# A change to a kernel

A Trainium2 kernel in raw Bass. Each change is traced through the code before it is run; then its result is given, and at the end why.

## The inputs

From the reference program:

~~~python
kernel_name = 'mk_macaron_d1_jaxref_r8_7181f5'
~~~

The reference program's inputs, by name, type and shape:

~~~text
L0_attn_x: float32 [8, 512, 128]
L0_attn_W_q: float32 [128, 128]
L0_attn_W_k: float32 [128, 128]
L0_attn_W_v: float32 [128, 128]
L0_attn_W_o: float32 [128, 128]
L0_ffn_ln1_g: float32 [128]
L0_ffn_ln1_b: float32 [128]
L0_ffn_Wqkv: float32 [128, 384]
L0_ffn_bqkv: float32 [384]
L0_ffn_Wo: float32 [128, 128]
L0_ffn_bo: float32 [128]
L0_ffn_ln2_g: float32 [128]
L0_ffn_ln2_b: float32 [128]
L0_ffn_gate_w: float32 [128, 8]
L0_ffn_W1: float32 [8, 128, 512]
L0_ffn_b1: float32 [8, 512]
L0_ffn_W2: float32 [8, 512, 128]
L0_ffn_b2: float32 [8, 128]
L0_ffn_rW1: float32 [128, 512]
L0_ffn_rb1: float32 [512]
L0_ffn_rW2: float32 [512, 128]
L0_ffn_rb2: float32 [128]
L0_ffn_coef_w: float32 [128, 2]
L0_ffn_coef_b: float32 [2]
~~~

## The kernel

This version passes the check below. Parts that the changes do not touch are left out, as marked.

~~~python
from contextlib import ExitStack
import concourse.bass as bass
from concourse import mybir
F32 = mybir.dt.float32
BF16 = mybir.dt.bfloat16
I32 = mybir.dt.int32
U32 = mybir.dt.uint32
ALU = mybir.AluOpType
ACT = mybir.ActivationFunctionType
AX = mybir.AxisListType
P = 128
BATCH, SEQ, D = 8, 512, 128
HEADS, DH = 16, 8
TOKENS = BATCH * SEQ
TILES = TOKENS // P
# ... lines 16 to 29 left out
SLOTS = TOKENS // ROWS + EXPERTS - 1
# ... lines 31 to 44 left out
class Core:
    def __init__(self, nc, ctx, args):
        def sb(name, shape, dt=F32):
            return ctx.enter_context(nc.sbuf_tensor(name, shape, dt))
        self.nc, self.a = nc, args
        self.x_tok = sb("x_tok", [P, TILES, D])
        self.y_tok = sb("y_tok", [P, TILES, D])
        self.x_feat = sb("x_feat", [P, TOKENS])
        self.q_stack = [sb(f"q_stack{i}", [P, HEADS, SEQ], BF16) for i in range(2)]
        self.k_stack = [sb(f"k_stack{i}", [P, HEADS, SEQ], BF16) for i in range(2)]
        self.v_sb = [sb(f"v{i}", [P, TPB, HEADS, VW]) for i in range(2)]
        self.maxes = sb("maxes", [P, HEADS * TPB])
        self.ident = sb("ident", [P, P])
        self.w_qkv = sb("w_qkv", [P, 3 * D])
        self.b_qk = sb("b_qk", [P, 2])
        self.b_v = sb("b_v", [P, D])
        self.w_o = sb("w_o", [P, D])
        self.b_o = sb("b_o", [P, D])
        self.ln = sb("ln", [P, 4])
        self.a_w = sb("a_w", [P, 6, D])
        self.res = sb("res", [P, PACK])
        self.gate_w = sb("gate_w", [P, EXPERTS + 2])
        self.gate_b = sb("gate_b", [P, EXPERTS + 2])
        self.marks = sb("marks", [P, 2, P])
        self.before_ones = sb("before_ones", [P, P], BF16)
        self.all_ones = sb("all_ones", [P, P], BF16)
        self.rank = sb("rank", [P, EXPERTS])
        self.up_to = sb("up_to", [P, EXPERTS, EXPERTS])
        self.row_marks = sb("row_marks", [P, TOKENS // ROWS])
        self.slot_marks = sb("slot_marks", [1, SLOTS])
        def dram(name, shape, dt):
            return nc.dram_tensor(name, shape, dt).ap()
        self.sems = []
        self.zero = sb("zero", [P, ROWS // P, D + 1])
        self.ln_loaded = self.sem("ln_loaded")
        self.x_loaded = [self.sem(f"x_loaded{c}") for c in range(CHUNKS)]
        self.rows_zeroed = self.sem("rows_zeroed")
        self.q_dram = dram("q_dram", [BATCH, HEADS, DH, PARTS, SEQ], BF16)
        self.k_dram = dram("k_dram", [BATCH, HEADS, DH, PARTS, SEQ], BF16)
        self.v_dram = dram("v_dram", [BATCH, P, TPB * HEADS * VW], F32)
        self.o_dram = dram("o_dram", [P, TPB * SEQ], F32)
        self.d_dram = dram("d_dram", [HEADS, SEQ], F32)
        self.sorted_dram = [dram(f"sorted_dram{i}", [SLOTS * ROWS, D + 1], F32) for i in range(2)]
        self.done_dram = dram("done_dram", [TOKENS, D], F32)
    def sem(self, name):
        self.sems.append(self.nc.alloc_semaphore(name))
        return self.sems[-1]
    def end_layer(self):
        self.nc.clear_and_free_semaphores(self.sems)
        self.nc.all_engine_barrier()
        self.sems = []
def setup(k):
    nc, a = k.nc, k.a
    with ExitStack() as ctx:
        filled, zeroed = k.sem("filled"), k.sem("zeroed")
        block = ctx.enter_context(nc.Block())
        @block.sync
        def _(sp):
            tokens = a["x"].rearrange("b (t p) d -> p (b t) d", p=P)
            for c, s in enumerate(k.x_loaded):
                chunk = slice(c * TILES // CHUNKS, (c + 1) * TILES // CHUNKS)
                sp.dma_start(k.x_tok[:, chunk, :], tokens[:, chunk, :]).then_inc(s, 16)
                if c == 0:
                    sp.dma_start(k.ln[:], a["ln"]).then_inc(k.ln_loaded, 16)
        @block.gpsimd
        def _(pool):
            pool.memset(k.ident[:], 0.0).then_inc(filled, 1)
            pool.wait_ge(filled, 1)
            pool.affine_select(out=k.ident[:], in_=k.ident[:], compare_op=ALU.not_equal, fill=1.0,
                               base=0, pattern=[[-1, P]], channel_multiplier=1).then_inc(filled, 1)
            pool.wait_ge(filled, 2)
        @block.vector
        def _(dve):
# ... lines 118 to 123 stand in the diff
    loads = [
        (k.w_qkv[:], a["w_qkv"]), (k.b_qk[:], a["b_qk"]), (k.b_v[:], a["b_v"]),
        (k.w_o[:], a["w_o"]), (k.b_o[:], a["b_o"]), (k.a_w[:], a["a_w"].rearrange("w i o -> i w o")),
        (k.gate_w[:, 0:EXPERTS], a["gate_w"]), (k.gate_w[:, EXPERTS:], a["coef_w"]),
        (k.res[:], a["mlp"][EXPERTS]), (k.gate_b[:], a["gate_b"]), (k.rank[:], a["rank"]),
        (k.up_to[:], a["up_to"]), (k.row_marks[:], a["row_marks"]), (k.slot_marks[:], a["slot_marks"]),
    ]
    for dst, src in loads:
        sp.dma_start(dst, src).then_inc(loaded, 16)
    for rows in k.sorted_dram:
# ... lines 134 to 154 stand in the diff
        n_st = len(stages)
        stats = sb("stats", [P, n_st * C, TC, 6])
        total, apart, var, sd, r, t, shift = (
            sb(n, [P, n_st * C, TC]) for n in ("total", "apart", "var", "sd", "r", "t", "shift"))
        extra, step, varied, rooted, ready, applied, applied_too, turned, gated, *moved = (
            k.sem(f"{name}_{n}")
            for n in ("extra", "step", "varied", "rooted", "ready", "applied", "applied_too", "turned",
                      "gated", "moved0", "moved1"))
# ... lines 163 to 169 stand in the diff
            jobs = [(0, 0), (0, 1), (0, 2), (1, 0), (0, 3), (1, 1), (1, 2), (1, 3)]
        last_of = {c: j for j, (s, c) in enumerate(jobs) if s == n_st - 1}
        first_of = {c: j for j, (s, c) in enumerate(jobs) if s == 0}
        def when_moved(eng, b):
            eng.wait_ge(moved[b % 2], b // 2 + 1)
        def when_applied(eng, j):
            eng.wait_ge(applied, j + 1)
            if ACT_TILES < TC:
                eng.wait_ge(applied_too, j + 1)
        if first:
            @block.sync
            def _(sp):
                load_weights(k, loaded, marks_loaded, sp)
        @block.gpsimd
        def _(pool):
            if first:
                for i in range(2):
                    clear_stacks(k, i, extra, pool)
                return
            for j, (s, c) in enumerate(jobs):
                src, dst = stages[s]
                pool.wait_ge(ready, j + 1)
                for i in range(ACT_TILES, TC):
                    last = pool.tensor_scalar(dst[:, c * TC + i, 0:D], src[:, c * TC + i, :],
                                              r[:, j, i:i + 1], shift[:, j, i:i + 1], ALU.mult, ALU.add)
                last.then_inc(applied_too, 1)
        def gate_logits(pe, c):
            for b in range(c * BC, (c + 1) * BC):
                when_moved(pe, b)
                for t in range(b * TPB, (b + 1) * TPB):
                    last = pe.matmul(ps_gate[:, t * GATE:(t + 1) * GATE], k.x_feat[:, t * P:(t + 1) * P],
                                     k.gate_w[:], start=True, stop=True)
                last.then_inc(gated, 1)
        @block.tensor
        def _(pe):
            src = stages[-1][1]
            for c in range(C):
                when_applied(pe, last_of[c])
                for b in range(c * BC, (c + 1) * BC):
                    if b >= RING:
                        when_moved(pe, b - RING)
                    for i in range(TPB):
                        last = pe.transpose(ps[:, b % RING, i * P:(i + 1) * P], src[:, b * TPB + i, 0:D],
                                            k.ident[:])
                    last.then_inc(turned, 1)
                if ps_gate is not None and c >= 1:
                    gate_logits(pe, c - 1)
            if ps_gate is not None:
                gate_logits(pe, C - 1)
                pe.wait_ge(gated, BATCH)
        @block.scalar
        def _(act):
            def apply(j):
                s, c = jobs[j]
                src, dst = stages[s]
                act.wait_ge(ready, j + 1)
                for i in range(ACT_TILES):
                    last = act.activation(dst[:, c * TC + i, 0:D], src[:, c * TC + i, :], ACT.Identity,
                                          scale=r[:, j, i:i + 1], bias=shift[:, j, i:i + 1])
                last.then_inc(applied, 1)
            def to_features(b):
                act.wait_ge(turned, b + 1)
                act.activation(k.x_feat[:, b * SEQ:(b + 1) * SEQ], ps[:, b % RING],
                               ACT.Identity, scale=gain, bias=bias).then_inc(moved[0], 1)
            if first:
                act.wait_ge(k.ln_loaded, 16)
            for j in range(len(jobs)):
                act.wait_ge(varied, j + 1)
                act.activation(sd[:, j], var[:, j], ACT.Sqrt).then_inc(rooted, 1)
                if j >= 1:
                    apply(j - 1)
                    if j >= 2 and jobs[j - 2][0] == n_st - 1:
# ... lines 242 to 245 left out
        @block.vector
        def _(dve):
# ... lines 248 to 251 left out
                ins.then_inc(step, 1)
                return n
            def after(count):
                dve.wait_ge(step, count)
            def statistics(j):
                s, c = jobs[j]
                src = stages[s][0]
                if s > 0:
                    when_applied(dve, first_of[c])
                elif first:
                    dve.wait_ge(k.x_loaded[c], 16)
                for i in range(TC):
                    last = done(dve.bn_stats(stats[:, j, i, :], src[:, c * TC + i, :]))
                return last
            def roots(j):
                new, old = j < len(jobs), j >= 1
                p = j - 1
                if new:
                    even, odd = stats[:, j, :, 1], stats[:, j, :, 4]
                    after(statistics(j))
                    a1 = done(dve.tensor_tensor(apart[:, j], even, odd, ALU.subtract))
                    a2 = done(dve.tensor_tensor(var[:, j], stats[:, j, :, 2], stats[:, j, :, 5], ALU.add))
                    a3 = done(dve.tensor_tensor(total[:, j], even, odd, ALU.add))
                if old:
                    dve.wait_ge(varied, p + 1)
                    dve.wait_ge(rooted, p + 1)
                    b1 = done(dve.reciprocal(r[:, p], sd[:, p]))
                if new:
                    after(a1)
                    a1 = done(dve.tensor_tensor(apart[:, j], apart[:, j], apart[:, j], ALU.mult))
                if old:
                    after(b1)
                    b1 = done(dve.tensor_tensor(t[:, p], r[:, p], r[:, p], ALU.mult))
                if new:
                    after(max(a1, a2))
                    a1 = done(dve.scalar_tensor_tensor(
                        out=var[:, j], in0=apart[:, j], scalar=float(D // 4), in1=var[:, j],
                        op0=ALU.mult, op1=ALU.add))
                if old:
                    after(b1)
                    b1 = done(dve.tensor_tensor(t[:, p], t[:, p], var[:, p], ALU.mult))
                if new:
                    after(a1)
                    dve.tensor_scalar(var[:, j], var[:, j], 1.0 / D, EPS, ALU.mult, ALU.add
                                      ).then_inc(varied, 1)
                if old:
                    after(b1)
                    b1 = done(dve.tensor_scalar(t[:, p], t[:, p], -0.5, 1.5, ALU.mult, ALU.add))
                    after(b1)
                    b1 = done(dve.tensor_tensor(r[:, p], r[:, p], t[:, p], ALU.mult))
                    after(b1)
                    dve.scalar_tensor_tensor(out=shift[:, p], in0=total[:, p], scalar=-0.5,
                                             in1=r[:, p], op0=ALU.mult, op1=ALU.mult
                                             ).then_inc(ready, 1)
            def to_features(b):
                dve.wait_ge(turned, b + 1)
                dve.tensor_scalar(k.x_feat[:, b * SEQ:(b + 1) * SEQ], ps[:, b % RING],
                                  gain, bias, ALU.mult, ALU.add).then_inc(moved[1], 1)
            if first:
                dve.wait_ge(k.ln_loaded, 16)
            for j in range(len(jobs)):
                roots(j)
                if j >= 3 and jobs[j - 3][0] == n_st - 1:
                    to_features(jobs[j - 3][1] * BC + 1)
            roots(len(jobs))
            late = [c for c in range(C) if last_of[c] > len(jobs) - 4]
            for c in late:
                to_features(c * BC + 1)
            when_moved(dve, BATCH - 2)
            when_moved(dve, BATCH - 1)
            if first:
                dve.wait_ge(marks_loaded, 16)
# ... lines 324 to 333 stand in the diff
        def sb(n, shape, dt=F32):
# ... lines 335 to 341 stand in the diff
        part = sb("part", [P, SLOTS, PARTS, SEQ], BF16)
        v_out = sb("v_out", [P, 2, TPB, HEADS, VW])
        projected, taken, whole, first, less1, second, *third = map(sem, (
            "projected", "taken", "whole", "first", "less1", "second", "third0", "third1"))
        v_done, v_moved, v_ones = map(sem, ("v_done", "v_moved", "v_ones"))
        stored = [sem(f"stored{i}") for i in range(SLOTS)]
        v_stored = [sem(f"v_stored{i}") for i in range(2)]
        if rope:
# ... lines 350 to 356 stand in the diff
            return rope and n % 2 == 1
        def when_split(eng, n):
            if rope:
                eng.wait_ge(third[n % 2], n // 2 + 1)
            else:
                eng.wait_ge(third[0], n + 1)
        def third_part(eng, n):
            eng.wait_ge(less1, n + 1)
            eng.wait_ge(second, n + 1)
            eng.tensor_tensor(part[:, n % SLOTS, 2, :], rest[:, n % SLOTS], part[:, n % SLOTS, 1, :],
                              ALU.subtract).then_inc(third[by_vector(n)], 1)
        @block.sync
        def _(sp):
            if rope:
                sp.dma_start(table[:], k.a["rope"].rearrange("s p t -> p s t")).then_inc(t_loaded, 16)
            for n, (b, s) in enumerate(items):
                when_split(sp, n)
                sp.dma_start((k.q_dram, k.k_dram)[s][b].rearrange("h d i t -> (h d) i t"),
                             part[:, n % SLOTS]).then_inc(stored[n % SLOTS], 16)
                if s == 1:
                    sp.wait_ge(v_moved, b + 1)
                    sp.dma_start(k.v_dram[b], v_out[:, b % 2].rearrange("p t h w -> p (t h w)")
                                 ).then_inc(v_stored[b % 2], 16)
                if n == SLOTS + 1:
                    sp.wait_ge(stored[0], 16)
                    sp.wait_ge(stored[1], 16)
# ... lines 383 to 390 stand in the diff
                    pe.matmul(ps[:, n % RING, 0], k.a_w[:, 2 * s, :], x, start=True, stop=True)
                    pe.matmul(ps[:, n % RING, 1], k.a_w[:, 2 * s + 1, :], x, start=True,
                              stop=True).then_inc(projected, 1)
                else:
                    pe.matmul(ps[:, n % RING, 0], k.w_qkv[:, s * D:(s + 1) * D], x, start=True,
                              stop=True).then_inc(projected, 1)
                if s == 0:
                    if b >= 2:
                        pe.wait_ge(v_moved, b - 1)
                    for t in range(TPB):
                        last = pe.matmul(ps_v[:, b % 2, t * P:(t + 1) * P], x[:, t * P:(t + 1) * P],
                                         k.a_w[:, 4, :] if rope else k.w_qkv[:, 2 * D:],
                                         start=True, stop=True)
                    last.then_inc(v_done, 1)
        def v_slot(eng, b):
            eng.wait_ge(v_done, b + 1)
            eng.wait_ge(v_ones, 1)
            if b >= 2:
                eng.wait_ge(v_stored[b % 2], 16 * (b // 2))
        def v_of(t):
            return t.rearrange("p (t h d) -> p t h d", t=TPB, d=DH)
        def part_slot(eng, n):
            if n >= SLOTS:
# ... lines 414 to 419 stand in the diff
            for n, (b, s) in enumerate(items):
                part_slot(act, n)
                if rope:
                    if n >= LAG:
                        second_part(n - LAG)
                    act.wait_ge(whole, n + 1)
                    act.copy(part[:, n % SLOTS, 0, :], full[:, n % SLOTS]).then_inc(first, 1)
                    if s == 1:
                        v_slot(act, b)
                        act.copy(v_out[:, b % 2, :, :, 0:DH], v_of(ps_v[:, b % 2])).then_inc(v_moved, 1)
                else:
                    bias = k.b_qk[:, s:s + 1]
                    act.wait_ge(projected, n + 1)
                    act.activation(part[:, n % SLOTS, 0, :], ps[:, n % RING, 0], ACT.Identity,
                                   bias=bias).then_inc(first, 1)
                    if n >= SLOTS:
                        act.wait_ge(second, n - SLOTS + 1)
                    act.activation(full[:, n % SLOTS], ps[:, n % RING, 0], ACT.Identity,
                                   bias=bias).then_inc(taken, 1)
            if rope:
                for n in range(N - LAG, N):
# ... lines 441 to 446 stand in the diff
            def less_first(n, dst):
                return dve.tensor_tensor(dst, full[:, n % SLOTS], part[:, n % SLOTS, 0, :], ALU.subtract)
            def rests(n):
                dve.wait_ge(first, n + 1)
                if n >= SLOTS:
                    when_split(dve, n - SLOTS)
                less_first(n, rest[:, n % SLOTS]).then_inc(less1, 1)
            for n, (b, s) in enumerate(items):
                if rope:
                    dve.wait_ge(projected, n + 1)
                    if n >= TURNS:
                        dve.wait_ge(whole, n - TURNS + 1)
                    dve.tensor_tensor(turn[:, n % TURNS, 0], ps[:, n % RING, 0], table[:, 0], ALU.mult)
                    dve.tensor_tensor(turn[:, n % TURNS, 1], ps[:, n % RING, 1], table[:, 1],
                                      ALU.mult).then_inc(taken, 1)
                    if n >= LAG:
                        rests(n - LAG)
                    if n > LAG and by_vector(n - LAG - 1):
                        third_part(dve, n - LAG - 1)
                else:
                    dve.wait_ge(taken, n + 1)
                    rests(n)
                    less_first(n, part[:, n % SLOTS, 1, :]).then_inc(second, 1)
                    if s == 1:
                        v_slot(dve, b)
                        dve.tensor_tensor(v_out[:, b % 2, :, :, 0:DH], v_of(ps_v[:, b % 2]),
                                          k.b_v[:].rearrange("p (h d) -> p h d", d=DH).unsqueeze(1
                                          ).to_broadcast([P, TPB, HEADS, DH]), ALU.add
                                          ).then_inc(v_moved, 1)
            if rope:
                for n in range(N - LAG, N):
                    rests(n)
                for n in range(N - LAG - 1, N):
                    if by_vector(n):
                        third_part(dve, n)
        @block.gpsimd
        def _(pool):
            for n in range(N):
                if rope:
                    pool.wait_ge(taken, n + 1)
                    if n >= SLOTS:
                        pool.wait_ge(less1, n - SLOTS + 1)
                    pool.tensor_tensor(full[:, n % SLOTS], turn[:, n % TURNS, 0],
                                       turn[:, n % TURNS, 1], ALU.add).then_inc(whole, 1)
                    if n > LAG and not by_vector(n - LAG - 1):
                        third_part(pool, n - LAG - 1)
                else:
                    third_part(pool, n)
            if rope:
                for n in range(N - LAG - 1, N):
                    if not by_vector(n):
                        third_part(pool, n)
    return [*((st, 16 * len(range(i, N, SLOTS))) for i, st in enumerate(stored)),
            *((st, 16 * BATCH // 2) for st in v_stored)]
def load_parts(k, sp, b, par, half, sem):
    h = slice(half * HALF, (half + 1) * HALF)
    for stack, parts, slots in ((k.q_stack, k.q_dram, Q_SLOTS), (k.k_stack, k.k_dram, K_SLOTS)):
        for s, i in enumerate(slots):
            sp.dma_start(stack[par][s * DH:(s + 1) * DH, h, :],
                         parts[b, h, :, i].rearrange("h d t -> d h t")).then_inc(sem, 16)
def load_v(k, sp, b, par, sem):
    sp.dma_start(k.v_sb[par][:].rearrange("p t h w -> p (t h w)"), k.v_dram[b]).then_inc(sem, 16)
def attend(k, loads, stores, w_out, bias, dst, name):
    nc = k.nc
    UNITS = 2 * HEADS
    GROUPS = HEADS // 4
    MAXES = HEADS * TPB
    HM = MAXES // 2
    RING = 3
    BLOCK_UNITS = MAXES + 2
    TURN = (HM + TPB + 1, TPB)
# ... lines 518 to 520 left out
    with ExitStack() as ctx:
        def sb(n, shape, dt=F32):
            return ctx.enter_context(nc.sbuf_tensor(f"{name}_{n}", shape, dt))
        def pb(n, shape):
            return ctx.enter_context(nc.psum_tensor(f"{name}_{n}", shape, F32))
        def sem(n):
            return k.sem(f"{name}_{n}")
        ps_q = pb("ps_q", [P, RING, SEQ])
# ... lines 529 to 540 left out
        *loaded, v_loaded = loads
# ... lines 542 to 551 left out
        block = ctx.enter_context(nc.Block())
        def rounds(eng, one):
            one(0, 0, True, False)
            one(1, 1, True, True)
            with eng.Fori(1, BATCH // 2 - 1) as i:
# ... lines 557 to 567 left out
        def load_stack(sp, b, par, half):
            load_parts(k, sp, b, par, half, loaded[half])
# ... lines 570 to 597 left out
        @block.sync
        def _(sp):
            for sem_, value in stores:
# ... lines 601 to 603 left out
            def one(r, par, pass1, pass2):
# ... lines 605 to 613 left out
                if not last_round(r):
                    if pass2:
                        sp.wait_ge(k_scored, UNITS * r - UNITS + UNITS // 2)
                    else:
                        sp.wait_ge(loaded[0], 16 * LOADS)
# ... lines 619 to 621 left out
                if not last_round(r):
                    if pass2:
                        sp.wait_ge(k_scored, UNITS * r)
                    else:
                        sp.wait_ge(loaded[1], 16 * LOADS)
# ... lines 627 to 637 left out
        @block.tensor
        def _(pe):
            def await_slot(r, u, later):
                before = u - RING
                if before == TURN[1] and not later:
                    before -= RING
# ... lines 644 to 650 left out
            def score_queries(r, par, n, later):
                h, t = n // TPB, n % TPB
                u = unit_of(n)
                if n == 0:
                    pe.wait_ge(loaded[0], 16 * LOADS * (r + 1))
                if n == HM:
                    pe.wait_ge(loaded[1], 16 * LOADS * (r + 1))
                await_slot(r, u, later)
                pe.matmul(ps_q[:, u % RING], k.q_stack[par][0:MAX_ROW, h, t * P:(t + 1) * P],
                          k.k_stack[par][0:MAX_ROW, h, :], start=True, stop=True).then_inc(q_scored, 1)
            def turn_maxes(count, half, more):
                pe.wait_ge(q_maxed, MAXES * count - (0 if half else HM) + (2 if more else 0))
                pe.transpose(ps_q[0:HM, TURN[half] % RING, 0:P], maxes[:, half * HM:(half + 1) * HM],
# ... lines 664 to 723 left out
            for b in range(BATCH):
# ... lines 725 to 728 left out
                if b >= RING:
                    pe.wait_ge(out_added, b - RING + 1)
                for t in range(TPB):
                    at = b * SEQ + t * P
                    last = pe.matmul(ps_q[:, b % RING, t * P:(t + 1) * P], k.x_feat[:, at:at + P], w_out,
                                     start=True, stop=True)
                last.then_inc(out_multiplied, 1)
        @block.vector
        def _(dve):
# ... lines 738 to 741 left out
            def one(r, par, pass1, pass2):
                for n in range(MAXES):
                    if pass1:
                        dve.wait_ge(q_scored, MAXES * r + n + 1)
                        dve.tensor_reduce(maxes[:, n:n + 1], ps_q[:, unit_of(n) % RING], AX.X,
# ... lines 747 to 750 left out
            if bias is not None:
                dve.wait_ge(biased, 1)
            for b in range(BATCH):
# ... lines 754 to 762 left out
                dve.tensor_tensor(d, d, ps_q[:, b % RING], ALU.add).then_inc(out_added, 1)
            dve.wait_ge(out_added, BATCH)
        @block.scalar
        def _(act):
# ... lines 767 to 771 left out
            def move_max(idx, half, later):
# ... lines 773 to 775 left out
                act.mul(m_row[:], ps_q[0:HM, TURN[half] % RING, 0:P], -1.0).then_inc(m_first, 1)
# ... lines 777 to 779 left out
                act.mul(m_part[:, half, 0, :], ps_q[0:HM, TURN[half] % RING, 0:P],
# ... lines 781 to 802 left out
        @block.gpsimd
        def _(pool):
# ... lines 805 to 826 left out
            if bias is not None:
                pool.tensor_tensor(dst[:], dst[:], bias[:].unsqueeze(1).to_broadcast([P, TILES, D]),
# ... lines 829 to 833 left out
def mixture(k, z, ps_l, first, out, name):
# ... lines 835 to 837 left out
    sorted_dram = k.sorted_dram[0 if first else 1]
# ... lines 839 to 841 left out
    with ExitStack() as ctx:
        def sb(n, shape, dt=F32):
            return ctx.enter_context(nc.sbuf_tensor(f"{name}_{n}", shape, dt))
        def sem(n):
            return k.sem(f"{name}_{n}")
        ps_h = ctx.enter_context(nc.psum_tensor(f"{name}_psh", [P, FC, SEQ], F32))
        ps_y = ctx.enter_context(nc.psum_tensor(f"{name}_psy", [P, 2, SEQ], F32))
        logit = sb("logit", [P, TILES, E + 2])
        prob = sb("prob", [P, TILES, E + 2])
        pick = sb("pick", [P, TILES, E])
        pick16 = sb("pick16", [P, TILES, E], BF16)
        best = sb("best", [P, 2, TILES])
        total = sb("total", [P, 2, TILES])
        scan = [sb(f"scan{i}", [P, TILES, E]) for i in range(2)]
# ... lines 856 to 862 left out
        position = sb("position", [P, TILES], U32)
        w_best = sb("w_best", [P, TILES])
        w_res = sb("w_res", [P, TILES])
        res_bias = sb("res_bias", [P, TILES // 2, D])
# ... lines 867 to 886 left out
        block = ctx.enter_context(nc.Block())
# ... lines 888 to 894 left out
        def over_slots(eng, one, first):
            turns = SLOTS // STEP
            for n in range(first, STEP):
                one(n, n)
            with eng.Fori(1, turns) as i:
# ... lines 900 to 903 left out
        def over_batches(eng, one, between=None):
# ... lines 905 to 908 left out
            with eng.Fori(1, BATCH // 2) as i:
                one(2 * i, 0)
                one(2 * i + 1, 1)
        @block.sync
        def _(sp):
# ... lines 914 to 923 left out
            sp.wait_ge(scattered, 16 * TILES)
# ... lines 925 to 940 left out
            if out is not None:
                for b in range(BATCH):
# ... lines 943 to 946 left out
                    sp.dma_start(out[b].rearrange("(t p) d -> p t d", p=P),
                                 k.x_tok[:, b * TPB:(b + 1) * TPB, :]).then_inc(result_stored, 16)
                sp.wait_ge(result_stored, 16 * BATCH)
        @block.tensor
        def _(pe):
# ... lines 952 to 966 left out
            def count():
                pe.wait_ge(picked, 1)
                every = pick16[:].rearrange("p t e -> p (t e)")
                pe.matmul(ps_l[:, 1, 0:TILES * E], k.before_ones[:], every, start=True, stop=True)
                pe.matmul(ps_l[:, 1, TILES * E:], k.all_ones[:], every, start=True,
# ... lines 972 to 1029 left out
        @block.scalar
        def _(act):
            act.wait_ge(step, 5)
            act.activation(prob[:], logit[:], ACT.Exp).then_inc(exped, 1)
            def res_one(b, par):
                if not isinstance(b, int) or b >= 2:
                    act.wait_ge(r_down, b - 1)
                for c in range(FC):
                    act.wait_ge(r_up, FC * b + c + 1)
                    act.activation(hidden[:, par, c, :], ps_h[:, c], ACT.Gelu,
                                   bias=b1_of(res, c)).then_inc(r_gelu, 1)
            over_batches(act, res_one)
            act.wait_ge(r_down, BATCH)
            def one(n, s):
                if not isinstance(n, int) or n >= 2:
                    act.wait_ge(down, n - 1)
                for c in range(FC):
# ... lines 1047 to 1049 left out
                    act.activation(hidden[:, s % 2, c, 0:ROWS],
                                   ps_h[:, at // 2, at % 2 * ROWS:(at % 2 + 1) * ROWS], ACT.Gelu,
                                   bias=b1_of(weights[:, s], c)).then_inc(gelu, 1)
            over_slots(act, one, 0)
        @block.vector
        def _(dve):
# ... lines 1056 to 1061 left out
            for i, s in SOFT:
                bias = k.gate_b[:, s].unsqueeze(1).to_broadcast([P, TILES, s.stop - s.start])
                here = ps_l[:, 0, 0:TILES * (E + 2)].rearrange("p (t e) -> p t e", e=E + 2)[:, :, s]
                if i == 1:
                    link(dve.tensor_tensor(logit[:, :, s], here, bias, ALU.add))
# ... lines 1067 to 1079 left out
            rank = k.rank[:].unsqueeze(1).to_broadcast([P, TILES, E])
# ... lines 1081 to 1087 left out
            link(dve.tensor_copy(scan[0][:].rearrange("p t e -> p (t e)"), ps_l[:, 1, TILES * E:]))
            src, dst, shift = scan[0], scan[1], 1
            while shift < TILES:
                dve.tensor_copy(dst[:, 0:shift, :], src[:, 0:shift, :]).then_inc(step, 1)
                n += 1
                link(dve.tensor_tensor(dst[:, shift:, :], src[:, shift:, :], src[:, 0:TILES - shift, :],
                                       ALU.add))
                src, dst, shift = dst, src, 2 * shift
            every = src[:, TILES - 1, :]
# ... lines 1097 to 1109 left out
            link(dve.tensor_tensor(dst[:], src[:], ends[:].unsqueeze(1).to_broadcast([P, TILES, E]), ALU.add))
            link(dve.tensor_tensor(dst[:], dst[:], ps_l[:, 1, TILES * E:].rearrange(
                "p (t e) -> p t e", e=E), ALU.subtract))
            link(dve.tensor_tensor(dst[:], dst[:], ps_l[:, 1, 0:TILES * E].rearrange(
# ... lines 1114 to 1119 left out
            def add_res(b, par):
                dve.wait_ge(r_down, b + 1)
                for t in range(TPB):
                    y = k.y_tok[:, bass.ds(b * TPB + t, 1), :].rearrange("p t d -> p (t d)")
# ... lines 1124 to 1127 left out
                x = k.x_tok[:, bass.ds(b * TPB, TPB), :]
                dve.scalar_tensor_tensor(out=x, in0=k.y_tok[:, bass.ds(b * TPB, TPB), :], scalar=0.5,
                                         in1=x, op0=ALU.mult, op1=ALU.add).then_inc(halved, 1)
            over_batches(dve, add_res)
            def move_feat(n, s):
                dve.wait_ge(turned, n + 1)
                if not isinstance(n, int) or n >= 2:
                    dve.wait_ge(up, FC // 2 * (n - 1))
                if not isinstance(n, int) or n >= W_RING:
                    dve.wait_ge(out_stored[s], 16 * R * ((n - s) // STEP))
                dve.tensor_copy(row_token[:, s, :], rows_in[:, s, :, D].bitcast(U32)).then_inc(noted, 1)
                dve.tensor_scalar(feat[:, s % 2, :], ps_l[:, s % 2, 0:ROWS], k.ln[:, 2:3], k.ln[:, 3:4],
                                  ALU.mult, ALU.add).then_inc(moved, 1)
            def move_out(n, s):
                dve.wait_ge(down, n + 1)
                if not isinstance(n, int) or n >= W_RING:
                    dve.wait_ge(out_stored[s], 16 * R * ((n - s) // STEP))
                b2 = weights[:, s, B2_AT:].unsqueeze(1).to_broadcast([P, R, D])
                dve.tensor_tensor(rows_out[:, s], ps_y[:, s % 2, 0:ROWS].rearrange("p (r d) -> p r d", r=R),
                                  b2, ALU.add).then_inc(out_moved, 1)
            def one(n, s):
                if not isinstance(n, int) or n + 1 < SLOTS:
                    move_feat(n + 1, (s + 1) % STEP)
                if not isinstance(n, int) or n >= 1:
                    move_out(n - 1, (s - 1) % STEP)
            move_feat(0, 0)
            over_slots(dve, one, 0)
            move_out(SLOTS - 1, (SLOTS - 1) % STEP)
            dve.wait_ge(halved, BATCH)
            for b in range(BATCH - POOL_BATCHES):
                dve.wait_ge(fetched[b], 16)
                for t in range(b * TPB, (b + 1) * TPB):
                    dve.scalar_tensor_tensor(out=k.x_tok[:, t, :], in0=returned[:, t, 0:D],
                                             scalar=w_best[:, t:t + 1], in1=k.x_tok[:, t, :],
                                             op0=ALU.mult, op1=ALU.add).then_inc(summed, 1)
            dve.wait_ge(summed, TPB * (BATCH - POOL_BATCHES))
        @block.gpsimd
        def _(pool):
            pool.iota(z[:, :, D].bitcast(U32), [[P, TILES]], base=0, channel_multiplier=1
                      ).then_inc(numbered, 1)
            pool.wait_ge(numbered, 1)
            pool.wait_ge(res_ready, 1)
            for i in range(2):
                s = slice(i * TILES // 2, (i + 1) * TILES // 2)
                if i:
                    pool.wait_ge(r_based, i)
                pool.tensor_tensor(res_bias[:], res[:, B2_AT:].unsqueeze(1).to_broadcast([P, TILES // 2, D]),
                                   bcast_free(w_res[:, s], D), ALU.mult).then_inc(r_bias, 1)
                pool.wait_ge(r_bias, i + 1)
                pool.tensor_tensor(k.y_tok[:, s, :], k.y_tok[:, s, :], res_bias[:],
                                   ALU.add).then_inc(r_based, 1)
            pool.wait_ge(routed, 3)
            if first:
                pool.wait_ge(k.rows_zeroed, 32)
            for t in range(TILES):
                pool.indirect_dma_start(sorted_dram, bass.IndirectOffsetOnAxis(position[:, t:t + 1], 0),
                                        z[:, t, :], None).then_inc(scattered, 16)
            def send_back(n, s):
                pool.wait_ge(out_moved, n + 1)
                pool.sem_inc(sending, 1)
                for r in range(R):
                    pool.indirect_dma_start(
                        k.done_dram, bass.IndirectOffsetOnAxis(row_token[:, s, r:r + 1], 0),
                        rows_out[:, s, r, :], None, bounds_check=TOKENS - 1, oob_is_err=False
                    ).then_inc(out_stored[s], 16)
            over_slots(pool, send_back, 0)
            pool.wait_ge(scattered, 16 * TILES)
            pool.wait_ge(halved, BATCH)
            for i in range(POOL_BATCHES):
                b = BATCH - POOL_BATCHES + i
                s = slice(b * TPB, (b + 1) * TPB)
                pool.wait_ge(fetched[b], 16)
                pool.tensor_tensor(returned[:, s, 0:D], returned[:, s, 0:D], bcast_free(w_best[:, s], D),
                                   ALU.mult).then_inc(weighed, 1)
                pool.wait_ge(weighed, i + 1)
                pool.tensor_tensor(k.x_tok[:, s, :], k.x_tok[:, s, :], returned[:, s, 0:D],
                                   ALU.add).then_inc(pool_summed, 1)
            pool.wait_ge(pool_summed, POOL_BATCHES)
def first_loads(k, name):
# ... lines 1207 to 1216 stand in the diff
            normalize(k, [(k.y_tok, z)], k.ln[:, 2:3], k.ln[:, 3:4], f"{name}_ln2", ps_gate=ps_l[:, 0, :])
            mixture(k, z, ps_l, first, out, f"{name}_moe")
    k.end_layer()
def attention_layer(k, name):
    loads = first_loads(k, name)
    with k.nc.sbuf_tensor(f"{name}_z", [P, TILES, D], F32) as z:
        normalize(k, [(k.x_tok, z)], 1.0, 0.0, f"{name}_ln")
    stores = project(k, True, loads, f"{name}_proj")
    attend(k, loads, stores, k.a_w[:, 5, :], None, k.x_tok, f"{name}_att")
    k.end_layer()
def macaron(nc, args, out):
    with ExitStack() as ctx:
        k = Core(nc, ctx, args)
        setup(k)
        ffn_layer(k, "f0", True)
        attention_layer(k, "a0")
        ffn_layer(k, "f1", False, out)
def rope_tables():
    import math
    import numpy as np
    pos = np.arange(SEQ, dtype=np.float32)[:, None]
    freqs = np.exp(np.float32(-math.log(10000.0)) * np.arange(0, DH, 2, dtype=np.float32) / np.float32(DH))
    angles = (pos * freqs.astype(np.float32)).astype(np.float32)
    sin = np.sin(angles).astype(np.float32).T
    cos = np.cos(angles).astype(np.float32).T
    both = np.zeros((2, HEADS, DH // 2, 2, SEQ), np.float32)
    both[0, :, :, 0] = cos
    both[0, :, :, 1] = cos
    both[1, :, :, 0] = -sin
    both[1, :, :, 1] = sin
    return both.reshape(2, P, SEQ)
def marks():
    import numpy as np
    f = np.float32
    return {
        "ones": np.stack([np.triu(np.ones((P, P), f), 1), np.ones((P, P), f)], 1),
        "rank": np.tile(np.arange(EXPERTS, 0, -1, dtype=f), (P, 1)),
        "up_to": np.tile(np.tril(np.ones((EXPERTS, EXPERTS), f)), (P, 1, 1)),
        "row_marks": np.tile(np.arange(0, TOKENS, ROWS, dtype=f), (P, 1)),
        "slot_marks": np.arange(SLOTS, dtype=f).reshape(1, SLOTS),
    }
def kernel(**inputs):
    import numpy as np
    import concourse.bacc as bacc
    from concourse.bass_utils import run_bass_kernel_spmd
    g = {n[len("L0_"):]: np.asarray(a) for n, a in inputs.items()}
    def swapped(w):
        return w.reshape(D // 2, 2, D)[:, ::-1].reshape(D, D)
    def packed(w1, b1, w2, b2):
        return np.concatenate([w1, w2.reshape(FC, P, D).transpose(1, 0, 2).reshape(P, FC * D),
                               b1.reshape(FC, P).T, np.tile(b2, (P, 1))], 1)
    wq, wk = g["attn_W_q"], g["attn_W_k"]
    arrays = {
        "x": g["attn_x"],
        "a_w": np.stack([wq.T, swapped(wq).T, wk.T, swapped(wk).T, g["attn_W_v"].T, g["attn_W_o"].T]),
        "rope": rope_tables(),
        "ln": np.stack([g["ffn_ln1_g"], g["ffn_ln1_b"], g["ffn_ln2_g"], g["ffn_ln2_b"]], 1),
        "w_qkv": g["ffn_Wqkv"], "b_qk": g["ffn_bqkv"][:2 * D].reshape(2, D).T,
        "b_v": np.tile(g["ffn_bqkv"][2 * D:], (P, 1)),
        "w_o": g["ffn_Wo"], "b_o": np.tile(g["ffn_bo"], (P, 1)),
        "gate_w": g["ffn_gate_w"], "coef_w": g["ffn_coef_w"],
        "gate_b": np.tile(np.concatenate([np.zeros(EXPERTS, np.float32), g["ffn_coef_b"]]), (P, 1)),
        "mlp": np.stack([packed(w1, b1, w2, b2) for w1, b1, w2, b2 in zip(
            [*g["ffn_W1"], g["ffn_rW1"]], [*g["ffn_b1"], g["ffn_rb1"]],
            [*g["ffn_W2"], g["ffn_rW2"]], [*g["ffn_b2"], g["ffn_rb2"]])]),
        **marks(),
    }
    nc = bacc.Bacc("TRN2", target_bir_lowering=False, num_devices=1)
    feeds, args = {}, {}
    for name, a in arrays.items():
        feeds[f"in_{name}"] = np.ascontiguousarray(a)
        args[name] = nc.dram_tensor(f"in_{name}", a.shape, F32, kind="ExternalInput").ap()
# ... lines 1289 to 1292 left out
~~~

## The check

Each version is built for the chip and then run in the instruction-level simulator with its race detector on. The run must end, and the outputs must be finite and agree with the reference within bounds. A version can fail by a data race, a semaphore race, a deadlock, NaN or inf, wrong values, a read of memory that it has not written, or a refusal by the build. The simulator fills memory that was never written with NaN and refuses most reads of bytes that still belong to an earlier tile. The race detector takes semaphore waits and drains, with what follows from them, as order. Queue order serves between TensorE's matmuls and transposes, except in the row-tile case below; on another engine it does not order a compute instruction's write after an earlier compute instruction's read, whatever the distance. It also counts as data races, when nothing orders them, two engines on one PSUM bank and 32-partition quadrant, reads included; two matmuls from different row tiles of one tiling mode into one bank and quadrant; and two Pool instructions in which different Q7 cores both read or both write the same 16 partitions, the cores being counted from each operand's start partition. A wait on an engine's compute instruction covers its earlier compute instructions. Most reads of SBUF or PSUM bytes last written under another tensor's name are refused, padding included.

## Change 1, to the kernel above

~~~diff
--- before.py
+++ after.py
@@ -118,6 +118,7 @@
             dve.memset(k.zero[:, :, 0:D], 0.0).then_inc(zeroed, 1)
             dve.memset(k.zero[:, :, D].bitcast(U32), NO_TOKEN).then_inc(zeroed, 1)
             dve.wait_ge(zeroed, 2)
+WEIGHT_LOADS = 14
 def load_weights(k, loaded, marks_loaded, sp):
     a = k.a
     sp.dma_start(k.marks[:], a["ones"]).then_inc(marks_loaded, 16)
@@ -134,21 +135,23 @@
         sp.dma_start(rows.rearrange("(a p r) d -> p a (r d)", p=P, r=ROWS // P),
                      k.zero[:].rearrange("p r d -> p (r d)").unsqueeze(1).to_broadcast(
                          [P, SLOTS, ROWS // P * (D + 1)])).then_inc(k.rows_zeroed, 16)
-    sp.wait_ge(loaded, 16 * len(loads))
+    assert len(loads) == WEIGHT_LOADS
+    sp.wait_ge(loaded, 16 * WEIGHT_LOADS)
 def clear_stacks(k, i, cleared, pool):
     pool.memset(k.q_stack[i][:].bitcast(F32), 0.0).then_inc(cleared, 1)
     pool.memset(k.k_stack[i][:].bitcast(F32), 0.0).then_inc(cleared, 1)
     pool.wait_ge(cleared, 3 * i + 2)
     pool.memset(k.k_stack[i][MAX_ROW:MAX_ROW + PARTS, :, :], 1.0).then_inc(cleared, 1)
     pool.wait_ge(cleared, 3 * i + 3)
-def normalize(k, stages, gain, bias, name, first=False, ps_gate=None):
+def normalize(k, stages, gain, bias, name, first=False, ps_gate=None, shared=None, memory=None):
     nc = k.nc
     C = CHUNKS
     TC = TILES // C
     BC = BATCH // C
-    RING = 6
+    RING = 3 if shared else 6
     ACT_TILES = TC if first else 5
-    with ExitStack() as ctx:
+    with ExitStack() as own:
+        ctx = memory or own
         def sb(n, shape):
             return ctx.enter_context(nc.sbuf_tensor(f"{name}_{n}", shape, F32))
         ps = ctx.enter_context(nc.psum_tensor(f"{name}_ps", [P, RING, SEQ], F32))
@@ -163,7 +166,7 @@
         if first:
             loaded, marks_loaded, widened = (
                 k.sem(f"{name}_{n}") for n in ("loaded", "marks_loaded", "widened"))
-        block = ctx.enter_context(nc.Block())
+        block = shared or ctx.enter_context(nc.Block())
         if n_st == 1:
             jobs = [(0, c) for c in range(C)]
         else:
@@ -324,10 +327,14 @@
                 dve.tensor_copy(k.before_ones[:], k.marks[:, 0]).then_inc(widened, 1)
                 dve.tensor_copy(k.all_ones[:], k.marks[:, 1]).then_inc(widened, 1)
                 dve.wait_ge(widened, 2)
-def project(k, rope, loads, name):
+    def when_loaded(eng):
+        if first:
+            eng.wait_ge(loaded, 16 * WEIGHT_LOADS)
+    return when_moved, when_loaded
+def project(k, rope, loads, name, shared=None, when_moved=None, when_loaded=None):
     nc = k.nc
     RING = 3
-    SLOTS = 6 if rope else 8
+    SLOTS = 6 if rope or shared else 8
     TURNS = 3
     LAG = 2
     with ExitStack() as ctx:
@@ -335,7 +342,7 @@
             return ctx.enter_context(nc.sbuf_tensor(f"{name}_{n}", shape, dt))
         def sem(n):
             return k.sem(f"{name}_{n}")
-        ps = ctx.enter_context(nc.psum_tensor(f"{name}_ps", [P, RING, 2, SEQ], F32))
+        ps = ctx.enter_context(nc.psum_tensor(f"{name}_ps", [P, RING, 2 if rope else 1, SEQ], F32))
         ps_v = ctx.enter_context(nc.psum_tensor(f"{name}_psv", [P, 2, SEQ], F32))
         full = sb("full", [P, SLOTS, SEQ])
         rest = sb("rest", [P, SLOTS, SEQ])
@@ -350,7 +357,7 @@
             table = sb("table", [P, 2, SEQ])
             turn = sb("turn", [P, TURNS, 2, SEQ])
             t_loaded = sem("t_loaded")
-        block = ctx.enter_context(nc.Block())
+        block = shared or ctx.enter_context(nc.Block())
         items = [(b, s) for b in range(BATCH) for s in range(2)]
         N = len(items)
         def by_vector(n):
@@ -383,8 +390,12 @@
                     load_parts(k, sp, 0, 0, 0, loads[0])
         @block.tensor
         def _(pe):
+            if when_loaded:
+                when_loaded(pe)
             for n, (b, s) in enumerate(items):
                 x = k.x_feat[:, b * SEQ:(b + 1) * SEQ]
+                if when_moved and s == 0:
+                    when_moved(pe, b)
                 if n >= RING:
                     pe.wait_ge(taken, n - RING + 1)
                 if rope:
@@ -414,6 +425,8 @@
                 eng.wait_ge(stored[n % SLOTS], 16 * (n // SLOTS))
         @block.scalar
         def _(act):
+            if when_loaded:
+                when_loaded(act)
             def second_part(n):
                 act.wait_ge(less1, n + 1)
                 act.copy(part[:, n % SLOTS, 1, :], rest[:, n % SLOTS]).then_inc(second, 1)
@@ -441,6 +454,8 @@
                     second_part(n)
         @block.vector
         def _(dve):
+            if when_loaded:
+                when_loaded(dve)
             dve.memset(v_out[:, :, :, :, DH:], 1.0).then_inc(v_ones, 1)
             if rope:
                 dve.wait_ge(t_loaded, 16)
@@ -1207,10 +1222,12 @@
     return [k.sem(f"{name}_{n}") for n in ("loaded0", "loaded1", "v_loaded")]
 def ffn_layer(k, name, first, out=None):
     loads = first_loads(k, name)
-    with k.nc.sbuf_tensor(f"{name}_z", [P, TILES, D], F32) as z:
-        normalize(k, [(k.x_tok, k.y_tok), (k.y_tok, z)], k.ln[:, 0:1], k.ln[:, 1:2], f"{name}_ln1",
-                  first)
-    stores = project(k, False, loads, f"{name}_proj")
+    with ExitStack() as memory:
+        z = memory.enter_context(k.nc.sbuf_tensor(f"{name}_z", [P, TILES, D], F32))
+        block = memory.enter_context(k.nc.Block())
+        waits = normalize(k, [(k.x_tok, k.y_tok), (k.y_tok, z)], k.ln[:, 0:1], k.ln[:, 1:2],
+                          f"{name}_ln1", first, shared=block, memory=memory)
+        stores = project(k, False, loads, f"{name}_proj", block, *waits)
     attend(k, loads, stores, k.w_o[:], k.b_o, k.y_tok, f"{name}_att")
     with k.nc.sbuf_tensor(f"{name}_z2", [P, TILES, D + 1], F32) as z:
         with k.nc.psum_tensor(f"{name}_psl", [P, 2, SEQ], F32) as ps_l:
~~~

### Trace

1. The diff, hunk by hunk.
   - `WEIGHT_LOADS = 14` replaces `len(loads)` in the SP wait, with an assert.
   - `normalize` gains `shared` and `memory`. Its PSUM ring is 3 when shared, else 6. Its tensors may live in the caller's stack and its block may be the caller's.
   - `normalize` returns `when_moved, when_loaded`. `project` takes them and drops SLOTS from 8 to 6 when shared.
   - `project`'s `ps` is `[P, RING, 1, SEQ]` without rope.
   - The PE, ACT and DVE programs of `project` start with `when_loaded`. PE also waits `when_moved(pe, b)` at s == 0.
   - `ffn_layer` runs both phases in one block and keeps `z` alive throughout.

2. Names and counts. The `loads` list has 3+3+2+3+3 = 14 entries, so the assert holds and the full count is 224. `when_loaded` names `loaded` only under `if first`, where it is bound. The call `project(k, False, loads, name, block, *waits)` fills shared, when_moved, when_loaded in order. Inside `project`, the semaphore called `first` does not touch `normalize`'s parameter, which the closure keeps.

3. PSUM. Shared: 3 banks (normalize) + 3 (`ps`) + 2 (`ps_v`) = 8 of 8. Rope: 6+2 = 8, with normalize's block already closed. For ln2, 6+2 = 8. `ps[:, n % RING, 0]` is valid with a third dimension of 1, and index 1 is used only under rope. The two phases never share a bank.

4. SBUF. Per partition:
   - x_tok, y_tok and x_feat take 49152, and the four stacks 65536.
   - The weights, marks, `res` and `zero` come to about 14.7 KB. The PSUM shapes imply FC = 4, and E and ROWS are taken as 8 and 256.
   - `v_sb` takes 4608 if VW is 9 (its definition is left out).
   - `z` adds 16384 and the statistics 3328. `full` and `rest` add 24576, `part` 18432 and `v_out` 4608.

   The sum is about 201,300 bytes against about 208 KiB usable (as the Trainium skill's SBUF page gives). Even VW = 16 leaves more than 4 KB. It fits.

5. Can the ring of 3 deadlock normalize? The two-stage jobs are (0,0),(0,1),(0,2),(1,0),(0,3),(1,1),(1,2),(1,3), so last_of = 3, 5, 6, 7.
   - b = 0, 1 need applied ≥ 4, which ACT gives at j = 4.
   - b = 2 needs applied ≥ 6, given at j = 6. b = 3 also needs batch 0 moved: ACT's `j - 2 == 3` falls at j = 5 and needs only turned ≥ 1.
   - b = 4 needs batch 1, which DVE moves at j = 6. This needs only turned ≥ 2.
   - b = 5 needs batch 2, which ACT moves at j = 7. It needs turned ≥ 3, already reachable.
   - b = 6 needs batch 3. On DVE, `late` is chunks 1, 2, 3, so this comes after `roots(8)`. That needs rooted ≥ 8, which ACT issues at j = 7 ahead of `apply(6)` and batch 2.
   - b = 7 needs batch 4, in ACT's tail, whose lines 242 to 245 are left out. Batch 4 itself needs turned ≥ 5, which depends on nothing later.

   The printed chain has no cycle, and the wait keeps PE off bank b % 3 until its reader is done.

6. Do the concatenated programs block each other? Every engine runs all of normalize, then project, and normalize waits on nothing from project. SP issues all weight loads before project's DMAs. DVE's tail waits for marks and for batches 6 and 7, which need only ACT, PE and DVE work already ahead. PE, having turned b = 7, proceeds to `when_loaded`. No hang appears.

7. x_feat without the barrier. ACT writes even batches with `.then_inc(moved[0], 1)`, DVE odd ones with `moved[1]`. PE waits moved[b % 2] ≥ b // 2 + 1: b = 0 → moved[0] ≥ 1, b = 3 → moved[1] ≥ 2, b = 7 → moved[1] ≥ 4. Each semaphore has one engine incrementing it in order. The s = 1 and V matmuls of a batch follow the s = 0 wait on PE. Closed.

8. Weights. `w_qkv` is read by PE, `b_qk` by ACT, `b_v` by DVE. Each waits for the full 224 in the first layer, so no partial DMA count is trusted. Pool's `third_part` reads no weight. In f1 the weights date from f0, across layer barriers.

9. The stacks. Pool clears `q_stack` and `k_stack` in f0's normalize, and SP now loads into `[0]` in the same block. Can that DMA overtake the memsets? Pool ends each clear with `pool.wait_ge(cleared, 3 * i + 3)` and only afterwards issues `third_part`. SP at n = SLOTS + 1 = 7 has passed `when_split(sp, 7)`, third[0] ≥ 8. That orders all memsets before `load_parts`. The eight Q7 cores are covered too, because the wait is on Pool's completion semaphore.

10. SLOTS = 6 and the waits at n = 7. SP waits stored[0] ≥ 16 while the n = 6 DMA is also raising stored[0]. Could mixed partial increments meet 16? The Trainium skill's DMA page warns of that when two DMAs share a semaphore in flight. Here ACT's `part_slot(act, 6)` waits stored[0] ≥ 16 before writing slot 0. DVE and Pool follow through `first`, `less1` and `second`, and only then can SP pass `when_split(sp, 6)`. DMA 0 is therefore complete before DMA 6 starts. Slot 1 with n = 7 behaves alike. The DRAM parts read are those of b = 0, stored by n = 0 and 1.

11. Other ring reuse with 6:
    - At n = 6 ACT waits second ≥ 1 before writing full[0]. `second` is DVE's last read of that slot.
    - DVE waits third[0] ≥ 1 before writing rest[0].
    - The last trip, n = 15, is slot 3. The returned totals are 48 for slots 0 to 3 and 32 for slots 4 and 5, summing to 16 DMAs.
    - PE at n = 3 waits taken ≥ 1, raised by ACT's second read of that bank.

12. Lifetimes. project's tensors leave their stack before the block closes, but no tensor is allocated between that and the close, so no address is handed out twice. normalize's tensors were entered on `memory` after the block, so they pop just before it. The frees stay last-in first-out. `attend` allocates only after the block has closed. Whether one block takes two functions per engine, emitted when decorated, is builder behaviour that the printed lines do not settle.

13. f1: Pool runs `ACT_TILES` = 5 to TC - 1 of each job, then project. PE and DVE wait on both `applied` and `applied_too`. Pool's normalize operands are disjoint from `full`, `rest` and `part`. `z` and y_tok are not touched by project. Semaphores are cleared only in `end_layer`, after `attend`.

14. Weighing. No fault has been found. The riskiest new access is SP's `load_parts` into stacks that Pool clears in the same block, closed by `pool.wait_ge(cleared, 3 * i + 3)` ahead of `third_part` and by `when_split`. Next is PE's read of x_feat, closed by `when_moved(pe, b)`. What remains is builder handling of the shared block and the unprinted ACT tail. The forecast is a pass.

Verdict before the run: it passes the check (chance of passing: 84 in 100).

### Result

The version passed the check.

## Why change 1 passed

A near version failed with a data race:

~~~text
RaceCondition: Single-core race (core 0)
READ(w_qkv) without proper synchronization with prior op WRITE(w_qkv) that updates f0_ln1_loaded to 16, but this READ only waited on f0_ln1_loaded >= 0. The prior op is SDMA packets on HWDGE queue of SP (qSPDynamicHW) engines 0,1,2,3,4,5,6,7,8,9,10,11,12,13,14,15 (#6 on engine 0).
Prior Instruction I-88 :  SP DMACopy out=[dt.float32@w_qkv_set:[[384, 128], [1, 384]]] in=[dt.float32@in_w_qkv_set:[[384, 128], [1, 384]]] queue=qSPDynamicHW mode=Copy oob_is_err=True cce_op=AluOpType.bypass single_packet=False ant_dge_precooked=True  update:S[f0_ln1_loaded]+=16
[cut]
~~~

From that version to this one:

~~~diff
--- before.py
+++ after.py
@@ -119,4 +119,5 @@
             dve.memset(k.zero[:, :, D].bitcast(U32), NO_TOKEN).then_inc(zeroed, 1)
             dve.wait_ge(zeroed, 2)
+WEIGHT_LOADS = 14
 def load_weights(k, loaded, marks_loaded, sp):
     a = k.a
@@ -135,5 +136,6 @@
                      k.zero[:].rearrange("p r d -> p (r d)").unsqueeze(1).to_broadcast(
                          [P, SLOTS, ROWS // P * (D + 1)])).then_inc(k.rows_zeroed, 16)
-    sp.wait_ge(loaded, 16 * len(loads))
+    assert len(loads) == WEIGHT_LOADS
+    sp.wait_ge(loaded, 16 * WEIGHT_LOADS)
 def clear_stacks(k, i, cleared, pool):
     pool.memset(k.q_stack[i][:].bitcast(F32), 0.0).then_inc(cleared, 1)
@@ -326,6 +328,9 @@
                 dve.tensor_copy(k.all_ones[:], k.marks[:, 1]).then_inc(widened, 1)
                 dve.wait_ge(widened, 2)
-    return when_moved
-def project(k, rope, loads, name, shared=None, when_moved=None):
+    def when_loaded(eng):
+        if first:
+            eng.wait_ge(loaded, 16 * WEIGHT_LOADS)
+    return when_moved, when_loaded
+def project(k, rope, loads, name, shared=None, when_moved=None, when_loaded=None):
     nc = k.nc
     RING = 3
@@ -386,4 +391,6 @@
         @block.tensor
         def _(pe):
+            if when_loaded:
+                when_loaded(pe)
             for n, (b, s) in enumerate(items):
                 x = k.x_feat[:, b * SEQ:(b + 1) * SEQ]
@@ -419,4 +426,6 @@
         @block.scalar
         def _(act):
+            if when_loaded:
+                when_loaded(act)
             def second_part(n):
                 act.wait_ge(less1, n + 1)
@@ -446,4 +455,6 @@
         @block.vector
         def _(dve):
+            if when_loaded:
+                when_loaded(dve)
             dve.memset(v_out[:, :, :, :, DH:], 1.0).then_inc(v_ones, 1)
             if rope:
@@ -1215,7 +1226,7 @@
         z = memory.enter_context(k.nc.sbuf_tensor(f"{name}_z", [P, TILES, D], F32))
         block = memory.enter_context(k.nc.Block())
-        when_moved = normalize(k, [(k.x_tok, k.y_tok), (k.y_tok, z)], k.ln[:, 0:1], k.ln[:, 1:2],
-                               f"{name}_ln1", first, shared=block, memory=memory)
-        stores = project(k, False, loads, f"{name}_proj", block, when_moved)
+        waits = normalize(k, [(k.x_tok, k.y_tok), (k.y_tok, z)], k.ln[:, 0:1], k.ln[:, 1:2],
+                          f"{name}_ln1", first, shared=block, memory=memory)
+        stores = project(k, False, loads, f"{name}_proj", block, *waits)
     attend(k, loads, stores, k.w_o[:], k.b_o, k.y_tok, f"{name}_att")
     with k.nc.sbuf_tensor(f"{name}_z2", [P, TILES, D + 1], F32) as z:
~~~

Merging `normalize` and `project` into one block removes the block end that stood between SP's weight loads and their first readers. In the passing kernel `project` opened its own `nc.Block()` only after SP's block program had ended with `sp.wait_ge(loaded, 16 * len(loads))`. In the shared block that SP wait holds back SP alone.

`when_moved(pe, b)` orders `x_feat`, but says nothing about `w_qkv`. The near version had only that. Its message reports a READ of `w_qkv` against I-88, the SP DMA that raises `f0_ln1_loaded`, with the reader having waited for `>= 0`. The reader is not printed. It is likely the PE matmul on `k.w_qkv[...]`.

This version adds `when_loaded(pe)`, `when_loaded(act)` and `when_loaded(dve)`, each waiting for 16 * 14 = 224 before the reads of `w_qkv`, `b_qk` and `b_v`. The near version also lacked the waits on ACT and DVE, but its printed message names only `w_qkv`. ACT reads `b_qk` only after `projected` and DVE reads `b_v` only after `v_done`, both raised by PE matmuls, so the PE wait alone already orders those two reads.

The deciding rule comes from the message and the DMA page: a read of bytes written by an SP DMA needs a wait that shows the DMA complete, here one on the DMA's semaphore. Where 14 DMAs share one, only the full total shows that each has landed. The assert ties the constant to the list. Pool's `third_part` reads no weight, and f1 reuses f0's weights across `end_layer`.

On a chip. No chip run of this version is shown, and a pass in the simulator leaves that open.

The trace in hindsight. The forecast was right. Step 8 decided it: PE, ACT and DVE each wait for 224 before reading weights. Step 7 rightly covers `x_feat` separately.

Step 6 is false where it says batches 6 and 7 "need only ACT, PE and DVE work": in f1 `ACT_TILES` is 5 and TC is 8, so Pool applies three tiles per job and PE waits on `applied_too`. Pool's normalize part stands ahead of its project part, so no cycle follows.

Step 14 ranks the stack loads as riskiest; the near version broke on the weights.

Step 4 rested on assumed FC, E, ROWS and VW, step 5 on ACT's unprinted tail, and step 12 left the builder's handling of a shared block open. The pass settles these for the check.

To carry over. When two phases are merged into one block, list every buffer the first phase loads by DMA, not only the tensor handed over. For each engine that reads one in the second phase, find a wait for the full total of the shared DMA semaphore, either its own or one that another engine made before raising a semaphore this engine waits on.
